# A change to a kernel

A Trainium2 kernel in raw Bass. Each change is traced through the code before it is run; then its result is given, and at the end why.

## The inputs

From the reference program:

~~~python
kernel_name = 'mk_lm_tower_d4_tok_ids512_r4_db50ca'
~~~

The reference program's inputs, by name, type and shape:

~~~text
x: int32 [16, 128]
L0_tok_token_emb_table: float32 [512, 120]
L0_tok_type_emb_table: float32 [5, 8]
L0_tok_ln_gamma: float32 [128]
L0_tok_ln_beta: float32 [128]
L0_attn_ln1_g: float32 [128]
L0_attn_ln1_b: float32 [128]
L0_attn_Wq: float32 [128, 128]
L0_attn_bq: float32 [128]
L0_attn_Wk: float32 [128, 128]
L0_attn_bk: float32 [128]
L0_attn_Wv: float32 [128, 128]
L0_attn_bv: float32 [128]
L0_attn_Wo: float32 [128, 128]
L0_attn_bo: float32 [128]
L0_attn_ln2_g: float32 [128]
L0_attn_ln2_b: float32 [128]
L0_attn_W1: float32 [128, 512]
L0_attn_b1: float32 [512]
L0_attn_W2: float32 [512, 128]
L0_attn_b2: float32 [128]
L0_ffn_Wr: float32 [128, 8]
L0_ffn_br: float32 [8]
L0_ffn_W1: float32 [8, 128, 512]
L0_ffn_b1: float32 [8, 512]
L0_ffn_W2: float32 [8, 512, 128]
L0_ffn_b2: float32 [8, 128]
L1_attn_Wq: float32 [256, 128]
L1_attn_Wk: float32 [256, 128]
L1_attn_Wv: float32 [256, 128]
L1_attn_Ww: float32 [256, 128]
L1_attn_Wbeta: float32 [8, 128]
L1_attn_bbeta: float32 [8]
L1_attn_Wg: float32 [8, 128]
L1_attn_bg: float32 [8]
L1_attn_Wo: float32 [128, 256]
L1_ffn_Wg: float32 [128, 32]
L1_ffn_W1: float32 [32, 128, 128]
L1_ffn_b1: float32 [32, 128]
L1_ffn_W2: float32 [32, 128, 128]
L1_ffn_b2: float32 [32, 128]
L2_attn_wq: float32 [128, 1024]
L2_attn_bq: float32 [1024]
L2_attn_wk: float32 [128, 1024]
L2_attn_bk: float32 [1024]
L2_attn_wv: float32 [128, 1024]
L2_attn_bv: float32 [1024]
L2_attn_score_w: float32 [256, 1]
L2_attn_score_b: float32 [1]
L2_attn_fc_w: float32 [1024, 128]
L2_attn_fc_b: float32 [128]
L2_attn_ln_g: float32 [128]
L2_attn_ln_b: float32 [128]
L2_ffn_Wr: float32 [128, 8]
L2_ffn_br: float32 [8]
L2_ffn_W1: float32 [8, 128, 128]
L2_ffn_b1: float32 [8, 128]
L2_ffn_W2: float32 [8, 128, 128]
L2_ffn_b2: float32 [8, 128]
L3_attn_Wqk: float32 [128, 256]
L3_attn_bqk: float32 [256]
L3_attn_lepe_w: float32 [128, 1, 3]
L3_attn_lepe_b: float32 [128]
L3_ffn_router_w: float32 [64, 128]
L3_ffn_bias_corr: float32 [64]
L3_ffn_Wg: float32 [64, 128, 160]
L3_ffn_Wu: float32 [64, 128, 160]
L3_ffn_Wd: float32 [64, 160, 128]
L3_ffn_sWg: float32 [128, 128]
L3_ffn_sWu: float32 [128, 128]
L3_ffn_sWd: float32 [128, 128]
~~~

## The kernel

This version passes the check below. Parts that the changes do not touch are left out, as marked.

~~~python
import math
from contextlib import ExitStack
import concourse.bass as bass
from concourse import mybir
f32 = mybir.dt.float32
f16 = mybir.dt.float16
i32 = mybir.dt.int32
u32 = mybir.dt.uint32
ALU = mybir.AluOpType
ACT = mybir.ActivationFunctionType
AX = mybir.AxisListType
T = 128
B = 16
# ... lines 14 to 16 left out
    def __init__(self, engine, sem, first=0):
        self.engine, self.sem, self.at = engine, sem, first
# ... lines 19 to 26 left out
    def sb(self, name, shape, dt=f32):
        return self.ctx.enter_context(self.nc.sbuf_tensor(name, shape, dt))
    def ps(self, name, shape, dt=f32):
        return self.ctx.enter_context(self.nc.psum_tensor(name, shape, dt))
    def sem(self, name):
        handle = self.nc.alloc_semaphore(name=name)
        Space.used.append(handle)
        return handle
# ... lines 35 to 47 left out
def sequences(engine, body, ahead=None, finish=None, count=B):
# ... lines 49 to 59 left out
def per_tile(row, tiles):
    return row.unsqueeze(1).to_broadcast([row.shape[0], tiles, row.shape[1]])
# ... lines 62 to 124 left out
        low = s.sb("low", [T, B])
        part = s.sb("part", [T, B, 8])
# ... lines 127 to 145 left out
            def _(g):
                g.wait_ge(ids_in, 16)
                for b in range(B):
                    g.indirect_dma_start(out=raw[:, b, 0:NTOK], out_offset=None, in_=W["L0_tok_token_emb_table"],
                                         in_offset=bass.IndirectOffsetOnAxis(ap=ids[:, b:b + 1], axis=0)
                                         ).then_inc(gathered, 16)
                K.fill(g, made)
# ... lines 153 to 175 left out
        self.ident = s.sb("ident", [T, T])
        self.ones = s.sb("ones", [T, T])
        self.up_to = s.sb("up_to", [T, T])
        self.before = s.sb("before", [T, T])
        self.after = s.sb("after", [T, T])
# ... lines 181 to 183 left out
        for m, op, base, sign in ((self.ident, ALU.is_equal, 0, 1), (self.up_to, ALU.is_ge, 0, 1),
                                  (self.before, ALU.is_gt, 0, 1), (self.after, ALU.is_gt, 0, -1)):
# ... lines 186 to 225 left out
def causal_linear_attention_block(nc, W, K, L0, xin, x2):
    HEADS, DH = 8, 16
    HALF = HEADS // 2
# ... lines 229 to 245 left out
        p_s = [s.ps(f"a0_p_s{a}", [T, HALF, T]) for a in range(2)]
        p_t, p_qk, p_v, p_n, p_at, p_o = (s.ps("a0_p_" + n, [T, 512]) for n in ("t", "qk", "v", "n", "at", "o"))
# ... lines 248 to 265 left out
                def queries(n, p, early):
                    g.wait_ge(qk_ready, n + 1)
                    if not early:
                        g.wait_ge(s_ps[1], n - 1)
                    spread(g, p, 1)
# ... lines 271 to 287 left out
                def low(n):
                    v.wait_ge(xb_ready, n + 1)
                    nc.vector.tensor_scalar(ex[:], xb[:], 0.0, None, ALU.min).then_inc(neg_ready, 1)
# ... lines 291 to 298 left out
                def values(n, p):
                    v.wait_ge(v_ps, n + 1)
                    nc.vector.tensor_tensor(v17[:, p, :, 0:DH], p_v[:, 0:D].rearrange("t (h d) -> t h d", h=HEADS),
                                            bv[:].rearrange("t (h d) -> t h d", h=HEADS), ALU.add).then_inc(v_ready, 1)
                def mask(b, a):
                    v.wait_ge(s_ps[a], b + 1)
                    nc.vector.tensor_tensor(sm[:, HALF * a:HALF * a + HALF], p_s[a][:], per_tile(K.up_to[:], HALF),
                                            ALU.mult).then_inc(sm_ready[a], 1)
                def finish(b):
                    v.wait_ge(o_ps, b + 1)
                    nc.vector.tensor_tensor(x2[:, b, :], xbo[:, b, :], p_o[:, 0:D], ALU.add).then_inc(x2_ready, 1)
# ... lines 310 to 344 left out
                def finish(b):
                    act.wait_ge(att_ps, b + 1)
                    nc.scalar.activation(att[:], p_at[:, 0:T], ACT.Copy).then_inc(att_ready, 1)
# ... lines 348 to 362 left out
                def project(n):
                    pe.wait_ge(h1t_ready, n + 1)
                    for k in range(2):
                        last = nc.tensor.matmul(p_qk[:, k * T:(k + 1) * T], wqk[:, k], h1t[:], start=True, stop=True)
                    last.then_inc(qk_ps, 1)
                def values(n, first):
                    if not first:
                        pe.wait_ge(v_ready, n)
                    nc.tensor.matmul(p_v[:, 0:D], h1t[:], wv[:], start=True, stop=True).then_inc(v_ps, 1)
# ... lines 372 to 388 left out
                def finish(b):
                    transpose_out(b)
                    project_out(b)
# ... lines 392 to 413 left out
def dense_ffn_block(nc, W, K, L0, x2):
    CH = 4
    with Space(nc) as s:
# ... lines 417 to 419 left out
        PAIRS = B // 2
# ... lines 421 to 426 left out
        hs_ready, t_ps, h2t_ready, h_ps, hid_ready, y_ps, y_done, base_ready = (s.sem("f_" + n) for n in (
            "hs_ready", "t_ps", "h2t_ready", "h_ps", "hid_ready", "y_ps", "y_done", "base_ready"))
# ... lines 429 to 446 left out
                def turn(b, p):
                    v.wait_ge(y_ps, b + 1)
                    nc.vector.tensor_tensor(K.h[:, bass.ds(2 * b, 2), :], K.h[:, bass.ds(2 * b, 2), :], p_y[p][:, 0:2],
                                            ALU.add).then_inc(y_done, 1)
# ... lines 451 to 518 left out
def router_logits_block(nc, name, K, xn, xn_dram, router, experts, logits, beside=None):
    Q = 4
    with Space(nc) as s:
# ... lines 522 to 526 left out
        t_ps, xt_ready, l_ps = (s.sem(name + "_" + n) for n in ("t_ps", "xt_ready", "l_ps"))
        with nc.Block() as block:
            @block.sync
            def _(sp):
                sp.dma_start(xn_dram.rearrange("(b t) c -> t b c", t=T), xn[:]).then_inc(router.stored, 16)
                if beside is not None:
                    beside(sp)
# ... lines 534 to 553 left out
            def _(act):
                for k in range(B // Q):
                    act.wait_ge(t_ps, k + 1)
                    nc.scalar.activation(xt[:, Q * k:Q * k + Q, :], p_t[k][:], ACT.Copy).then_inc(xt_ready, 1)
# ... lines 558 to 568 left out
def sort_block(nc, name, K, route, index, router, chosen=None, capacity=None, beside=None):
    E, P, NT = route.experts, route.picks, route.tiles
    COLS = B * E
    NB = max(1, COLS // 512)
    with Space(nc) as s:
# ... lines 574 to 579 left out
        mask = s.sb(name + "_mask", [T, B, E])
# ... lines 581 to 591 left out
        base = s.sb(name + "_base", [T, E])
# ... lines 593 to 601 left out
        lo = s.sb(name + "_lo", [T, B, P])
# ... lines 603 to 614 left out
            who_ps, own, filled = (s.sem(name + "_" + n) for n in (
                "consts", "mask_ready", "rank_ps", "cnt_ps", "col_ps", "col_ready", "cum_ps", "passed_ready",
                "te_ps", "cur_ready", "hots", "hots_used", "who_ps", "own", "filled"))
        with nc.Block() as block:
            @block.sync
            def _(sp):
                if beside is not None:
                    beside(sp)
                sp.wait_ge(router.stored, 16)
# ... lines 624 to 640 left out
            def _(v):
# ... lines 642 to 723 left out
                def turn(i, p):
# ... lines 725 to 738 left out
            def _(pe):
# ... lines 740 to 758 left out
                def turn(i, p):
                    for r in range(R):
                        if r % (R // 2) == 0:
                            pe.wait_ge(hots, 2 * i + r // (R // 2) + 1)
                        last = nc.tensor.matmul(p_who[:, 0:NT], low_hot[:, p, r], high_tok[:, p, r], start=False,
                                                stop=False)
                    last.then_inc(hots_used, 1)
# ... lines 766 to 779 left out
        w1, b1_t, _, _ = self.sources
# ... lines 781 to 783 left out
        _, _, w2, b2 = self.sources
# ... lines 785 to 789 left out
def expert_tiles_block(nc, name, K, route, xn_dram, o_dram, weights):
# ... lines 791 to 795 left out
    with Space(nc) as s:
# ... lines 797 to 806 left out
        w_ready, t_ps, xgt_ready, h_ps, hid_ready, o_ps, ob_ready = (
# ... lines 808 to 810 left out
        with nc.Block() as block:
# ... lines 812 to 823 left out
            def _(sp):
                for u in range(U):
                    sp.sem_inc(ob_ready[u], 1)
                def turn(i, p):
                    for half in range(U // 2):
                        pair = slice(2 * half, 2 * half + 2)
                        for u in (2 * half, 2 * half + 1):
                            sp.wait_ge(ob_ready[u], i + 2)
                        sp.dma_start(o_dram[bass.ds((U * i + 2 * half) * SLOTS, 2 * SLOTS), :].rearrange(
                            "(u p) c -> p u c", p=SLOTS), ob[:, pair, :]).then_inc(stored[half], 16)
# ... lines 834 to 837 left out
            def _(pe):
                pe.wait_ge(weights.loads, weights.count)
                def turn(i, p):
# ... lines 841 to 861 left out
            def _(act):
                def turn(i, p):
# ... lines 864 to 894 left out
def combine_block(nc, name, K, route, o_dram, n_seq, beside=None, gated=True):
    P = route.picks
# ... lines 897 to 947 left out
def top1_experts(nc, W, K, name, experts, chunks, soft_gate, weights=None):
# ... lines 949 to 951 left out
    with Space(nc) as s:
# ... lines 953 to 957 left out
        with Space(nc) as s2:
# ... lines 959 to 971 left out
            low = s2.sb(name + "_low", [T, B, experts])
# ... lines 973 to 976 left out
            with nc.Block() as block:
                @block.scalar
                def _(act):
                    if soft_gate:
                        act.wait_ge(low_ready, 1)
                        nc.scalar.activation(low[:], low[:], ACT.Exp).then_inc(exp_ready, 1)
                @block.vector
                def _(v):
                    chain = Own(v, own)
                    if soft_gate:
# ... lines 987 to 992 left out
                        values = low
                    else:
                        nc.vector.memset(route.gate[:], 1.0)
                        values = logits
# ... lines 997 to 1007 left out
def householder_attention(nc, W, K):
    NH, DH, PER, CK = 8, 32, 4, 32
    F = NH * DH
    PAIRS = B * NH
    diag_dram = nc.dram_tensor("a1_diag_dram", (T, PAIRS, CK), f32, kind="Internal").ap()
    inv_dram = nc.dram_tensor("a1_inv_dram", (PAIRS, T, CK), f32, kind="Internal").ap()
    with Space(nc) as s:
        wo = s.sb("a1_wo", [T, 2, D])
        kv = s.sb("a1_kv", [T, B, 2, F])
        wq = s.sb("a1_wq", [T, B, 2, F])
        bg = s.sb("a1_bg", [T, B, 2 * NH])
        ss = s.sb("a1_ss", [T, B, NH])
        wt = s.sb("a1_wt", [T, B, 4, T])
# ... lines 1021 to 1043 left out
def householder_projections(nc, K, xn, wkv, wwq, wbg, bbg, loads, kv, wq, bg, ss):
    NH, DH = 8, 32
    F = NH * DH
    with Space(nc) as s:
# ... lines 1048 to 1055 left out
        with nc.Block() as block:
            @block.gpsimd
            def _(g):
                for b in range(B):
                    g.wait_ge(w_done, b + 1)
                    if b >= 2:
                        g.wait_ge(ss_done, b - 1)
                    g.tensor_tensor(out=sq[:, b % 2], in0=wq[:, b, 0], in1=wq[:, b, 0], op=ALU.mult).then_inc(sq_ready, 1)
            @block.vector
            def _(v):
# ... lines 1066 to 1069 left out
                for b in range(B):
                    v.wait_ge(w_ps, b + 1)
                    nc.vector.tensor_copy(wq[:, b], p_wq[b % 2][:]).then_inc(w_done, 1)
# ... lines 1073 to 1077 left out
            def _(act):
                def transposed(b):
# ... lines 1080 to 1082 left out
                    nc.scalar.activation(xt[:, b % 2], p_t[b % 2][:, 0:T], ACT.Copy).then_inc(xt_ready, 1)
                transposed(0)
                for b in range(B):
# ... lines 1086 to 1088 left out
                    nc.scalar.activation(kv[:, b], p_kv[b % 2][:], ACT.Copy).then_inc(kv_done, 1)
            @block.tensor
            def _(pe):
                def transpose_in(b):
                    if b >= 2:
                        pe.wait_ge(xt_ready, b - 1)
                    nc.tensor.transpose(p_t[b % 2][:, 0:T], xn[:, b, :], K.ident[:]).then_inc(t_ps, 1)
# ... lines 1096 to 1108 left out
def diagonal_products(nc, K, wq, bg, ss, wt, diag_dram):
    NH, DH, PER, CK = 8, 32, 4, 32
    NC = T // CK
    with Space(nc) as s:
# ... lines 1113 to 1125 left out
        with nc.Block() as block:
# ... lines 1127 to 1136 left out
            def _(act):
                nc.scalar.activation(rw[:], ss[:], ACT.Sqrt).then_inc(norm_ready, 1)
                nc.scalar.activation(bg[:], bg[:], ACT.Exp, scale=-1.0).then_inc(exp_ready, 1)
                for b in range(B):
                    act.wait_ge(t_ps, b + 1)
                    nc.scalar.activation(wt[:, b], p_t[b % 2][:], ACT.Copy).then_inc(wt_ready, 1)
# ... lines 1143 to 1170 left out
            def _(pe):
                def transposes(b):
# ... lines 1173 to 1176 left out
                    for k in range(4):
                        rows = wq[:, b, 0] if k < 2 else bw[:, b % 2]
# ... lines 1179 to 1200 left out
            def _(sp):
                for i in range(B // 2):
                    sp.wait_ge(neg_ready, 2 * i + 2)
                    sp.dma_start(diag_dram[:, 2 * NH * i:2 * NH * i + 2 * NH],
                                 neg[:, 2 * i:2 * i + 2].rearrange("t u h c -> t (u h) c")).then_inc(stored, 16)
                sp.wait_ge(stored, 16 * (B // 2))
def invert_and_attend_ahead(nc, K, kv, wq, wt, diag_dram, inv_dram):
    NH, DH, PER, CK = 8, 32, 4, 32
    F = NH * DH
    NC = T // CK
    HALF = CK // 2
    with Space(nc) as s:
        low = s.sb("a1i_low", [T, NC, CK, CK])
# ... lines 1214 to 1218 left out
        p_s = s.ps("a1i_p_s", [T, PER, 512])
# ... lines 1220 to 1230 left out
        with nc.Block() as block:
            @block.sync
            def _(sp):
                sp.dma_start(low[:].rearrange("p n i j -> p (n i) j"), diag_dram.rearrange("t p c -> p t c")
                             ).then_inc(low_in, 16)
                sp.wait_ge(done, 1)
                sp.dma_start(inv_dram, inv[:].rearrange("p n k i -> p (n k) i")).then_inc(stored, 16)
                sp.wait_ge(stored, 16)
            @block.gpsimd
            def _(g):
                for n in range(NC):
                    g.affine_select(out=inv[:, n], in_=K.ones[:, 0:1].unsqueeze(2).to_broadcast([T, CK, CK]),
                                    compare_op=ALU.is_equal, fill=0.0, base=0, pattern=[[1, CK], [-1, CK]],
                                    channel_multiplier=0).then_inc(inv_made, 1)
                def masked(m, keep):
                    flat = m.rearrange("s r j t -> s (r j) t")
                    return g.affine_select(out=flat, in_=flat, compare_op=keep, fill=0.0, base=0,
                                           pattern=[[0, NH], [1, T]], channel_multiplier=-1)
                for b in range(B):
                    g.wait_ge(copied, 2 * b + 1)
                    masked(bm[:, b % 2], ALU.is_gt).then_inc(b_ready, 1)
# ... lines 1252 to 1254 left out
            def _(v):
                v.wait_ge(inv_made, NC)
# ... lines 1257 to 1266 left out
            def _(act):
                def turned(b):
                    act.wait_ge(t_ps, b + 1)
                    if b >= 2:
                        act.wait_ge(s_ps, b - 1)
                    nc.scalar.activation(wq[:, b, 1].rearrange("c (r t) -> c r t", r=2), p_t[0][:, 0:2], ACT.Copy)
                    nc.scalar.activation(kvt[:, b % 2], p_t[1][:], ACT.Copy).then_inc(t_ready, 1)
                def unmasked(b):
# ... lines 1275 to 1277 left out
                    for n, m in enumerate((bm, am)):
                        nc.scalar.activation(m[:, b % 2].rearrange("s r j t -> s j r t"),
                                             p_s[:, :, 2 * T * n:2 * T * n + 2 * T].rearrange("s j (r t) -> s j r t", r=2),
                                             ACT.Copy).then_inc(copied, 1)
                def applied(b):
                    act.wait_ge(r_ps, b + 1)
                    nc.scalar.activation(kv[:, b], p_r[b % 2][:], ACT.Copy).then_inc(r_done, 1)
                turned(0)
                for b in range(B):
                    unmasked(b)
                    if b + 1 < B:
                        turned(b + 1)
# ... lines 1290 to 1293 left out
            def _(pe):
                def transposes(b):
                    if b:
                        pe.wait_ge(t_ready, b)
                    for r in range(2):
                        nc.tensor.transpose(p_t[0][:, r], wq[:, b, 1, r * T:(r + 1) * T], K.ident[:])
                    for k in range(4):
                        last = nc.tensor.transpose(p_t[1][:, k], kv[:, b, k // 2, (k % 2) * T:(k % 2 + 1) * T], K.ident[:])
                    last.then_inc(t_ps, 1)
                def products(b):
# ... lines 1304 to 1306 left out
                    pe.nop(nofuse=True)
                    for r in range(2):
                        for j in range(PER):
                            d = slice(DH * j, DH * j + DH)
                            nc.tensor.matmul(p_s[:, j, r * T:(r + 1) * T], kvt[d, b % 2, 2 + r], wt[d, b, 2 + r],
                                             start=True, stop=True)
                    for r in range(2):
                        for j in range(PER):
                            d = slice(DH * j, DH * j + DH)
                            last = nc.tensor.matmul(p_s[:, j, (2 + r) * T:(3 + r) * T], kvt[d, b % 2, r],
                                                    wq[d, b, 1, r * T:(r + 1) * T], start=True, stop=True)
                    last.then_inc(s_ps, 1)
                def apply(b):
# ... lines 1320 to 1322 left out
                    pe.nop(nofuse=True)
                    for r in range(2):
                        for c in range(NC):
                            t = slice(CK * c, CK * c + CK)
                            for j in range(PER):
                                h = slice(DH * (PER * r + j), DH * (PER * r + j) + DH)
                                nc.tensor.matmul(p_r[b % 2][t, 0, h], bm[:, b % 2, r, j, t], kv[:, b, 0, h], start=True,
                                                 stop=True)
                    pe.wait_ge(a_ready, b + 1)
                    pe.nop(nofuse=True)
                    for r in range(2):
                        for j in range(PER):
                            h = slice(DH * (PER * r + j), DH * (PER * r + j) + DH)
                            last = nc.tensor.matmul(p_r[b % 2][DH * j:DH * j + DH, 1, r * T:(r + 1) * T], kv[:, b, 1, h],
                                                    am[:, b % 2, r, j], start=True, stop=True)
                    last.then_inc(r_ps, 1)
                transposes(0)
                products(0)
                transposes(1)
                for b in range(B):
                    if b + 1 < B:
                        products(b + 1)
                    if b + 2 < B:
                        transposes(b + 2)
                    apply(b)
def solve_and_attend(nc, K, wo, kv, wq, wt, inv_dram):
# ... lines 1349 to 1359 stand in the diff
        p_s = s.ps("a1s_p_s", [T, PER, 512])
# ... lines 1361 to 1536 stand in the diff
    REST = CAP - SLOTS
    assert 4 * REST == SLOTS
    NT = E + E // 4
    name = "L1_ffn"
    xn_dram = nc.dram_tensor(name + "_xn_dram", (NTOK, D), f32, kind="Internal").ap()
    o_dram = nc.dram_tensor(name + "_o_dram", (E * CAP, D), f32, kind="Internal").ap()
    with Space(nc) as s:
        route = Route(s, name, E, P, NT)
        weights = ExpertWeights(s, name, E, 1, W["L1_ffn_W1"], W["L1_ffn_b1_t"], W["L1_ffn_W2"], W["L1_ffn_b2"])
        xn = s.sb(name + "_xn", [T, B, D])
        router = RouterWeights(s, name + "_r", E, W["L1_ffn_Wg"])
        def first_loads(sp):
            router.load(sp)
            weights.load_first(sp)
        layer_norm_block(nc, name + "_ln", K.h, xn, beside=first_loads)
        with Space(nc) as s2:
            prob = s2.sb(name + "_prob", [T, B, E])
            router_logits_block(nc, name + "_r", K, xn, xn_dram, router, E, prob)
            index = s2.sb(name + "_index", [T, B, P])
            top = s2.sb(name + "_top", [T, B, 8])
            which = s2.sb(name + "_which", [T, B, 8], u32)
# ... lines 1558 to 1563 left out
                def _(act):
                    act.wait_ge(low_ready, 1)
                    nc.scalar.activation(prob[:], prob[:], ACT.Exp).then_inc(exp_ready, 1)
# ... lines 1567 to 1592 left out
        with nc.Block() as block:
            @block.vector
            def _(v):
# ... lines 1596 to 1598 left out
                chain.done(nc.vector.tensor_scalar(held[:], contrib[:], 1e-12, None, ALU.is_gt))
# ... lines 1600 to 1604 left out
def capacity_tiles_block(nc, name, K, route, xn_dram, o_dram, weights, rest):
# ... lines 1606 to 1610 left out
    with Space(nc) as s:
# ... lines 1612 to 1617 left out
        p_o = [s.ps(f"{name}_p_o{u}", [SLOTS, 4, D]) for u in range(U)]
        w_ready, t_ps, xgt_ready, h_ps, hid_ready, o_ps, ob_ready, stored = (
# ... lines 1620 to 1624 left out
        with nc.Block() as block:
# ... lines 1626 to 1640 left out
            def _(sp):
                def turn(i, p):
                    for u in range(U):
                        row = (U * i + u) * CAP
                        sp.wait_ge(ob_ready[u], i + 2)
                        sp.dma_start(o_dram[bass.ds(row, SLOTS), :], ob[:, u, 0, :]).then_inc(stored[u], 16)
                        sp.dma_start(o_dram[bass.ds(row + SLOTS, rest), :], ob[0:rest, u, 1, :]).then_inc(stored[u], 16)
# ... lines 1648 to 1651 left out
            def _(pe):
# ... lines 1653 to 1655 left out
                def turn(i, p):
                    pe.wait_ge(gathered[p][U], 8 * (i - p) + 16)
                    nc.tensor.transpose(p_t[0][:, SLOTS:2 * SLOTS], xg[:, p, U, :], K.ident[:])
                    for u in range(U):
                        pe.wait_ge(gathered[p][u], 8 * (i - p) + 16)
                        nc.tensor.transpose(p_t[u][:, 0:SLOTS], xg[:, p, u, :], K.ident[:]).then_inc(t_ps[u], 1)
                    for u in range(U):
# ... lines 1663 to 1665 left out
                        nc.tensor.matmul(p_t[u][:, 256:256 + CAP], w1b[:, p, u, :], xgt[:, u, :], start=True,
                                         stop=True).then_inc(h_ps[u], 1)
# ... lines 1668 to 1676 left out
            def _(act):
                act.wait_ge(weights.loads, weights.count)
                def turn(i, p):
                    for u in range(U):
                        act.wait_ge(t_ps[u], i + 3)
                        nc.scalar.activation(xgt[:, u, 0:SLOTS], p_t[u][:, 0:SLOTS], ACT.Copy).then_inc(xgt_ready[u], 1)
                        if u == 0:
                            nc.scalar.activation(xgt[:, :, SLOTS:CAP], p_t[0][:, SLOTS:2 * SLOTS].rearrange(
                                "c (u r) -> c u r", u=U), ACT.Copy).then_inc(rest_ready, 1)
                    for u in range(U):
                        act.wait_ge(h_ps[u], i + 1)
# ... lines 1688 to 1710 left out
def layer2_attention(nc, W, K):
    NH = 8
    with Space(nc) as s:
# ... lines 1714 to 1720 left out
        xs = s.sb("a2_xs", [D, B])
# ... lines 1722 to 1727 left out
        p_o = s.ps("a2_p_o", [T, 512])
        p_y = [s.ps(f"a2_p_y{n}", [T, 4, D]) for n in range(4)]
        loads, x_ps, xs_ready, v_ps, vs_ready, o_ps, at_ready, y_ps, pick_ready, base_ready, own = (
            s.sem("a2_" + n) for n in ("loads", "x_ps", "xs_ready", "v_ps", "vs_ready", "o_ps", "at_ready", "y_ps",
# ... lines 1732 to 1741 left out
        with nc.Block() as block:
            @block.gpsimd
            def _(g):
                g.wait_ge(loads, 96)
                g.tensor_tensor(out=y[:], in0=xn[:], in1=per_tile(fb[:], B), op=ALU.add).then_inc(base_ready, 1)
            @block.vector
            def _(v):
# ... lines 1749 to 1751 left out
                v.wait_ge(x_ps, 1)
                nc.vector.tensor_copy(xs[:], p_x[:, 0:B]).then_inc(xs_ready, 1)
                v.wait_ge(loads, 96)
                chain.done(nc.vector.tensor_scalar(bv[:], bv[:], float(T), None, ALU.mult))
                v.wait_ge(v_ps, 1)
                nc.vector.tensor_tensor(vs[:], vals, per_row(bv[:], B), ALU.add).then_inc(vs_ready, 1)
                v.wait_ge(o_ps, 1)
                nc.vector.tensor_copy(at_[:], p_o[0:B, 0:D]).then_inc(at_ready, 1)
# ... lines 1760 to 1765 left out
            def _(pe):
                for b in range(B):
                    last = nc.tensor.matmul(p_x[:, b:b + 1], xn[:, b], K.ones[:, 0:1], start=True, stop=True)
                last.then_inc(x_ps, 1)
# ... lines 1770 to 1773 left out
                last.then_inc(v_ps, 1)
# ... lines 1775 to 1787 left out
            def _(v):
                nc.vector.tensor_tensor(K.h[:], K.h[:], y[:], ALU.add).then_inc(own2, 1)
                v.wait_ge(own2, 1)
    end_of_layer(nc)
def rope_attention(nc, W, K, expert_loads):
    NH, DH = 16, 8
    PAIRS = B // 2
    with Space(nc) as s:
# ... lines 1796 to 1805 left out
        xs = s.sb("a3_xs", [T, 2, 2, D])
# ... lines 1807 to 1822 left out
        p_o = s.ps("a3_p_o", [T, 2, D])
# ... lines 1824 to 1843 left out
        with nc.Block() as block:
            @block.sync
            def _(sp):
                expert_loads(sp)
            @block.gpsimd
            def _(g):
                def tokens(n, p, early):
                    if not early:
                        g.wait_ge(kv_ps, n - 1)
                    g.tensor_copy(xs[:, p], xn[:, bass.ds(2 * n, 2), :]).then_inc(xs_ready, 1)
# ... lines 1854 to 1857 left out
                g.tensor_tensor(out=K.h[:], in0=K.h[:], in1=per_tile(lb[:], B), op=ALU.add).then_inc(base_ready, 1)
# ... lines 1859 to 1917 left out
            def _(act):
                def transposed(n, p):
                    act.wait_ge(xt_ps, n + 1)
                    nc.scalar.activation(xp[:, p, :, 1:T + 1], p_x[:, 0:2], ACT.Copy).then_inc(xp_ready, 1)
# ... lines 1922 to 1937 left out
            def _(pe):
# ... lines 1939 to 1943 left out
                def project(n, p):
                    pe.wait_ge(xp_ready, n + 1)
                    for u in range(2):
                        last = nc.tensor.matmul(p_q[:, u].rearrange("t n d -> t (n d)"), xp[:, p, u, 1:T + 1], wqk[:],
                                                start=True, stop=True)
                    last.then_inc(qk_ps, 1)
# ... lines 1950 to 1985 left out
        self.nc, self.W, self.K, self.xn = nc, W, K, xn
        self.wgu = s.sb(name + "_wgu", [D, 2, D])
        self.wd = s.sb(name + "_wd", [D, D])
        self.xs = s.sb(name + "_xs", [T, 2, D])
# ... lines 1990 to 1996 left out
            self.done = (s.sem(name + "_" + n) for n in ("loads", "xs_ready", "xt_ps", "xt_ready", "gu_ps", "sg_ready",
                                                         "hid_ready", "y_ps", "done"))
# ... lines 1999 to 2039 left out
def grouped_router_block(nc, name, W, K, xn, xn_dram, route, mask, scores, router, corr, corr_in):
    E, P, G, KEEP = route.experts, route.picks, 8, 4
    PER = E // G
# ... lines 2043 to 2049 left out
        marks_ready, exp_ready, own = (s.sem(name + "_" + n) for n in ("marks_ready", "exp_ready", "own"))
# ... lines 2051 to 2053 left out
            def _(g):
                for n in range(KEEP, G):
                    last = g.memset(marks[:, n:n + 1], -LOW * (n + 1))
                last.then_inc(marks_ready, 1)
            @block.scalar
            def _(act):
                nc.scalar.activation(scores[:], scores[:], ACT.Exp, scale=-1.0).then_inc(exp_ready, 1)
# ... lines 2061 to 2095 left out
def grouped_sort_block(nc, name, K, route, router, mask, scores, gate_dram, gates_stored, beside):
    E, P, NT = route.experts, route.picks, route.tiles
# ... lines 2098 to 2100 left out
    with Space(nc) as s:
# ... lines 2102 to 2114 left out
        base = s.sb(name + "_base", [T, E])
# ... lines 2116 to 2131 left out
            who_ps, own, scores_ready, total_ready, gate_ready = (s.sem(name + "_" + n) for n in (
                "consts", "mask_ready", "rank_ps", "cnt_ps", "col_ps", "col_ready", "cum_ps", "passed_ready",
                "te_ps", "cur_ready", "hots", "hots_used", "who_ps", "own", "scores_ready", "total_ready", "gate_ready"))
        with nc.Block() as block:
            @block.sync
            def _(sp):
                beside(sp)
                sp.wait_ge(gate_ready, 1)
                sp.dma_start(gate_dram.rearrange("(b t) e -> t b e", t=T), scores[:]).then_inc(gates_stored, 16)
                sp.wait_ge(router.stored, 16)
                sp.wait_ge(gates_stored, 16)
# ... lines 2143 to 2160 left out
            def _(v):
# ... lines 2162 to 2203 left out
                def turn(i, p):
# ... lines 2205 to 2218 left out
            def _(pe):
# ... lines 2220 to 2235 left out
                def turn(i, p):
                    for r in range(R):
                        if r % (R // 2) == 0:
                            pe.wait_ge(hots, 2 * i + r // (R // 2) + 1)
                        last = nc.tensor.matmul(p_who[:, 0:NT], low_hot[:, p, r], high_tok[:, p, r], start=False,
                                                stop=False)
                    last.then_inc(hots_used, 1)
                turns(pe, B * P // R, turn)
                nc.tensor.matmul(p_who[:, 0:NT], zeros_h[:], iota_h[:, 0:NT], start=False, stop=True).then_inc(who_ps, 1)
def gated_tiles_block(nc, name, W, K, route, xn_dram, o_dram, wgu, wd0, wd1, wgu_in, wd_in, H):
    E, NT = route.experts, route.tiles
    REST = H - T
# ... lines 2248 to 2251 left out
    with Space(nc) as s:
# ... lines 2253 to 2265 left out
        t_ps, xgt_ready, h_ps, sg_ready, hid_ready, ht_ps, ht_ready, o_ps, ob_ready = (
# ... lines 2267 to 2277 left out
        with nc.Block() as block:
# ... lines 2279 to 2291 left out
            def _(pe):
# ... lines 2293 to 2309 left out
                def down(t):
                    pe.wait_ge(rest_ready, t + 1)
                    pe.wait_ge(wd1_ready, t + 1)
                    for u in range(U):
                        part = slice(REST * u, REST * u + REST)
# ... lines 2315 to 2348 left out
            def _(act):
                experts = expert_registers(act)
                def rows(t):
# ... lines 2352 to 2358 left out
                def turned(t):
                    for u in range(U):
                        act.wait_ge(ht_ps[u], t + 1)
                        nc.scalar.activation(ht[:, u], p_t[u][:, 1], ACT.Copy).then_inc(ht_ready[u], 1)
                    act.wait_ge(rest_ps, t + 1)
                    nc.scalar.activation(rt[:], p_h[U - 1][:, OUT], ACT.Copy).then_inc(rest_ready, 1)
# ... lines 2365 to 2403 left out
                def outputs(t):
                    for u in range(U):
                        v.wait_ge(o_ps[u], t + 1)
                        if t:
                            v.wait_ge(stored[u // 2], 16 * t)
                        nc.vector.tensor_copy(ob[:, u, :], p_t[u][:, 3]).then_inc(ob_ready[u], 1)
# ... lines 2410 to 2440 left out
def grouped_experts(nc, W, K, weights):
    E, P, H = weights.E, 6, weights.H
# ... lines 2443 to 2474 left out
        K = Constants(nc, s)
# ... lines 2476 to 2497 left out
            def _(sp):
                sp.dma_start(out.rearrange("b t c -> t b c"), K.h[:]).then_inc(out_done, 16)
                sp.wait_ge(out_done, 16)
# ... lines 2501 to 2533 left out
~~~

## The check

Each version is built for the chip and then run in the instruction-level simulator with its race detector on. The run must end, and the outputs must be finite and agree with the reference within bounds. A version can fail by a data race, a semaphore race, a deadlock, NaN or inf, wrong values, a read of memory that it has not written, or a refusal by the build. The simulator fills memory that was never written with NaN and refuses most reads of bytes that still belong to an earlier tile.

## Change 1, to the kernel above

~~~diff
--- before.py
+++ after.py
@@ -1349,11 +1349,15 @@
     NH, DH, PER, CK = 8, 32, 4, 32
     NC = T // CK
     EARLY = T - CK
+    CHAINS = 2 * B
+    SLOTS_ = CHAINS + 2 * (NC - 1)
+    RING, LIVE, PART = 4, 8, 4
     with Space(nc) as s:
-        lo = s.sb("a1s_lo", [EARLY, 2, 2, PER, T])
-        xs = s.sb("a1s_xs", [T, 2, NH, CK])
-        rr = s.sb("a1s_rr", [T, 2, PER * DH])
-        uu = s.sb("a1s_uu", [T, 2, 2, PER * DH])
+        lo = s.sb("a1s_lo", [T, LIVE, PER, T])
+        uu = s.sb("a1s_uu", [T, LIVE, PER * DH])
+        xs = s.sb("a1s_xs", [T, RING, PER, T])
+        sk = s.sb("a1s_sk", [T, B + NC - 1, 2, PER * DH])
+        rr = s.sb("a1s_rr", [T, PER * DH])
         ut = s.sb("a1s_ut", [T, 2, T])
         cm = s.sb("a1s_cm", [T, PER, 2, T])
         ot = s.sb("a1s_ot", [T, 2, T])
@@ -1361,176 +1365,198 @@
         p_c = s.ps("a1s_p_c", [T, 2, 4, T])
         p_o = s.ps("a1s_p_o", [T, 4, T])
         p_h = s.ps("a1s_p_h", [T, 4, T])
-        l_ps, l_ready, ut_ps, ut_ready, c_ps, v_ps, ot_ready, h_ps, h_done = (s.sem("a1s_" + n) for n in (
-            "l_ps", "l_ready", "ut_ps", "ut_ready", "c_ps", "v_ps", "ot_ready", "h_ps", "h_done"))
-        e_ps, rr_ready, x_ps, uu_ready, cm_ready = ([s.sem(f"a1s_{n}{r}") for r in range(2)] for n in (
-            "e_ps", "rr_ready", "x_ps", "uu_ready", "cm_ready"))
-        x_in = [s.sem(f"a1s_x_in{p}") for p in range(2)]
+        edges, xs_zero, lo_zero, uu_zero, l_ps, l_copied, l_ready, e_ps, rr_ready, x_ps, uu_ready, ut_ps, ut_ready, c_ps, \
+            cm_ready, v_ps, ot_ready, h_ps, h_done = (s.sem("a1s_" + n) for n in (
+                "edges", "xs_zero", "lo_zero", "uu_zero", "l_ps", "l_copied", "l_ready", "e_ps", "rr_ready", "x_ps",
+                "uu_ready", "ut_ps", "ut_ready", "c_ps", "cm_ready", "v_ps", "ot_ready", "h_ps", "h_done"))
+        x_in = [s.sem(f"a1s_x_in{p}") for p in range(RING)]
+        sk_in = [s.sem(f"a1s_sk_in{p}") for p in range(B // PART)]
         def block_of(c):
             return slice(CK * c, CK * c + CK)
+        def blocks(i):
+            return [c for c in range(NC) if 0 <= i - 2 * c < CHAINS]
+        def loads_through(i):
+            return sum(len(blocks(k)) for k in range(i % RING, i + 1, RING))
         with nc.Block() as block:
             @block.sync
             def _(sp):
-                for n in range(B):
-                    if n >= 2:
-                        sp.wait_ge(x_ps[1], NC * (n - 1))
-                    sp.dma_start(xs[:, n % 2], inv_dram[NH * n:NH * n + NH].rearrange("p t c -> t p c")
-                                 ).then_inc(x_in[n % 2], 16)
+                def skewed(part):
+                    for c in range(NC):
+                        sp.dma_start(sk[block_of(c), PART * part + c:PART * part + c + PART],
+                                     kv[block_of(c), PART * part:PART * part + PART, 0].rearrange(
+                                         "p b (r n) -> p b r n", r=2)).then_inc(sk_in[part], 16)
+                def inverses(i):
+                    for c in blocks(i):
+                        first = PER * (i - 2 * c)
+                        sp.dma_start(xs[block_of(c), i % RING, :, block_of(c)],
+                                     inv_dram[first:first + PER, block_of(c)].rearrange("p t c -> t p c")
+                                     ).then_inc(x_in[i % RING], 16)
+                sp.wait_ge(xs_zero, 1)
+                for i in range(RING):
+                    inverses(i)
+                sp.wait_ge(edges, 1)
+                for part in range(B // PART):
+                    skewed(part)
+                for i in range(RING, SLOTS_):
+                    sp.wait_ge(x_ps, i - RING + 1)
+                    inverses(i)
+            @block.gpsimd
+            def _(g):
+                g.memset(sk[:, 0:NC - 1], 0.0)
+                g.memset(sk[:, B:B + NC - 1], 0.0).then_inc(edges, 1)
+                g.memset(lo[:, 0:2], 0.0)
+                g.memset(lo[:, 2:LIVE], 0.0).then_inc(lo_zero, 1)
+                for n in range(CHAINS):
+                    g.wait_ge(l_copied, n + 1)
+                    rows = lo[0:EARLY, n % LIVE, :, CK:T]
+                    g.affine_select(out=rows, in_=rows, compare_op=ALU.is_gt, fill=0.0, base=CK,
+                                    pattern=[[0, PER], [CK, NC - 1], [0, CK]], channel_multiplier=-1).then_inc(l_ready, 1)
             @block.vector
             def _(v):
-                def right_side(b, c, r):
-                    v.wait_ge(e_ps[r], (NC - 1) * b + c)
-                    nc.vector.tensor_tensor(rr[block_of(c), r], p_c[block_of(c), r, 0], kv[block_of(c), b, 0, r * T:(r + 1) * T],
-                                            ALU.add).then_inc(rr_ready[r], 1)
-                def mask(b, r):
-                    v.wait_ge(c_ps, b + 1)
-                    nc.vector.tensor_tensor(cm[:, :, r], p_s[:, :, (2 + r) * T:(3 + r) * T], per_tile(K.up_to[:], PER),
-                                            ALU.mult).then_inc(cm_ready[r], 1)
-                def outputs(b):
-                    v.wait_ge(v_ps, b + 1)
-                    nc.vector.tensor_tensor(ot[:].rearrange("c r t -> c (r t)"), p_o[:, 0:2].rearrange("c r t -> c (r t)"),
-                                            kv[:, b, 1], ALU.add).then_inc(ot_ready, 1)
+                def right_sides(i):
+                    if i < 2:
+                        part = 0
+                        v.wait_ge(sk_in[0], 16 * NC)
+                        if i:
+                            v.wait_ge(x_ps, i)
+                    else:
+                        v.wait_ge(e_ps, i - 1)
+                        part = min(i // 2, B - 1) // PART
+                        if i // 2 < B and i // 2 % PART == 0 and i % 2 == 0:
+                            v.wait_ge(sk_in[part], 16 * NC)
+                    nc.vector.tensor_tensor(rr[:], p_c[:, i % 2, 0], sk[:, i // 2, i % 2], ALU.add).then_inc(rr_ready, 1)
                 def finish(b):
                     v.wait_ge(h_ps, b + 1)
                     nc.vector.tensor_tensor(K.h[:, b, :], K.h[:, b, :], p_h[:, 0], ALU.add).then_inc(h_done, 1)
-                for b in range(B + 2):
-                    if 0 <= b - 2:
-                        outputs(b - 2)
-                    if b < B:
-                        for r in range(2):
-                            right_side(b, 1, r)
-                    if 0 <= b - 2:
-                        finish(b - 2)
-                    if 0 <= b - 1 < B:
-                        mask(b - 1, 0)
-                    if b < B:
-                        for r in range(2):
-                            right_side(b, 2, r)
-                    if 0 <= b - 1 < B:
-                        mask(b - 1, 1)
-                    if b < B:
-                        for r in range(2):
-                            right_side(b, 3, r)
+                def outputs(n):
+                    b, r = n // 2, n % 2
+                    v.wait_ge(v_ps, n + 1)
+                    nc.vector.tensor_tensor(ot[:, r], p_o[:, r], kv[:, b, 1, r * T:(r + 1) * T], ALU.add).then_inc(ot_ready, 1)
+                def mask(n):
+                    v.wait_ge(c_ps, n + 1)
+                    nc.vector.tensor_tensor(cm[:, :, n % 2], p_s[:, :, (2 + n % 2) * T:(3 + n % 2) * T],
+                                            per_tile(K.up_to[:], PER), ALU.mult).then_inc(cm_ready, 1)
+                nc.vector.memset(xs[:], 0.0).then_inc(xs_zero, 1)
+                nc.vector.memset(p_c[:, :, 0], 0.0)
+                nc.vector.memset(uu[:], 0.0).then_inc(uu_zero, 1)
+                v.wait_ge(uu_zero, 1)
+                for i in range(CHAINS + 9):
+                    if i < SLOTS_:
+                        right_sides(i)
+                    if i >= 10 and i % 2 == 0:
+                        finish((i - 10) // 2)
+                    if 0 <= i - 8 < CHAINS:
+                        outputs(i - 8)
+                    if 0 <= i - 7 < CHAINS:
+                        mask(i - 7)
             @block.scalar
             def _(act):
+                def turned(n):
+                    act.wait_ge(ut_ps, n + 1)
+                    nc.scalar.activation(ut[:, n % 2], p_o[:, 2 + n % 2], ACT.Copy, scale=-1.0).then_inc(ut_ready, 1)
                 def low(n):
                     act.wait_ge(l_ps, n + 1)
-                    nc.scalar.activation(lo[:, n % 2, :, :, CK:T].rearrange("s r j t -> s j r t"),
-                                         p_s[0:EARLY, :, 0:2 * T].rearrange("s j (r t) -> s j r t", r=2)[:, :, :, CK:T],
-                                         ACT.Copy, scale=-1.0).then_inc(l_ready, 1)
-                def solved(b, c):
-                    for r in range(2):
-                        act.wait_ge(x_ps[r], NC * b + c + 1)
-                        nc.scalar.activation(uu[block_of(c), b % 2, r], p_c[block_of(c), r, 1], ACT.Copy
-                                             ).then_inc(uu_ready[r], 1)
-                def turned(b):
-                    act.wait_ge(ut_ps, b + 1)
-                    nc.scalar.activation(ut[:], p_o[:, 2:4], ACT.Copy, scale=-1.0).then_inc(ut_ready, 1)
-                low(0)
-                for b in range(B + 1):
-                    if b < B:
-                        solved(b, 0)
-                    if b:
-                        turned(b - 1)
-                    if b < B:
-                        solved(b, 1)
-                        solved(b, 2)
-                        if b + 1 < B:
-                            low(b + 1)
-                        solved(b, 3)
+                    nc.scalar.activation(lo[0:EARLY, n % LIVE, :, CK:T], p_s[0:EARLY, :, n % 2 * T + CK:(n % 2 + 1) * T],
+                                         ACT.Copy, scale=-1.0).then_inc(l_copied, 1)
+                def solved(i):
+                    act.wait_ge(x_ps, i + 1)
+                    for c in reversed(blocks(i)):
+                        last = nc.scalar.activation(uu[block_of(c), (i - 2 * c) % LIVE], p_c[block_of(c), i % 2, 1],
+                                                    ACT.Copy)
+                    last.then_inc(uu_ready, 1)
+                act.wait_ge(lo_zero, 1)
+                act.wait_ge(uu_zero, 1)
+                for i in range(CHAINS + 7):
+                    if 0 <= i - 7:
+                        turned(i - 7)
+                    if i < CHAINS:
+                        low(i)
+                    if i < SLOTS_:
+                        solved(i)
             @block.tensor
             def _(pe):
-                def low(n):
+                def earlier(i):
+                    pe.wait_ge(uu_ready, i - 1)
+                    if i - 2 < CHAINS:
+                        pe.wait_ge(l_ready, i - 1)
+                    pe.nop(nofuse=True)
+                    for j in range(PER):
+                        for c in blocks(i):
+                            if c:
+                                n = (i - 2 * c) % LIVE
+                                last = nc.tensor.matmul(p_c[block_of(c), i % 2, 0, DH * j:DH * j + DH],
+                                                        lo[:, n, j, block_of(c)], uu[:, n, DH * j:DH * j + DH],
+                                                        start=True, stop=True)
+                    last.then_inc(e_ps, 1)
+                def solve(i):
+                    pe.wait_ge(x_in[i % RING], 16 * loads_through(i))
+                    pe.wait_ge(rr_ready, i + 1)
+                    if i >= 2:
+                        pe.wait_ge(uu_ready, i - 1)
+                    pe.nop(nofuse=True)
+                    for j in range(PER):
+                        last = nc.tensor.matmul(p_c[:, i % 2, 1, DH * j:DH * j + DH], xs[:, i % RING, j],
+                                                rr[:, DH * j:DH * j + DH], start=True, stop=True)
+                    last.then_inc(x_ps, 1)
+                def turn(n):
+                    pe.wait_ge(uu_ready, n + 7)
                     if n >= 2:
-                        for r in range(2):
-                            pe.wait_ge(cm_ready[r], n - 1)
-                    pe.nop(nofuse=True)
-                    for r in range(2):
-                        for j in range(PER):
-                            d = slice(DH * j, DH * j + DH)
-                            last = nc.tensor.matmul(p_s[0:EARLY, j, r * T + CK:(r + 1) * T], wt[d, n, r, 0:EARLY],
-                                                    wt[d, n, 2 + r, CK:T], start=True, stop=True)
-                    last.then_inc(l_ps, 1)
-                def earlier(b, c):
-                    if c == 1:
-                        pe.wait_ge(l_ready, b + 1)
-                    for r in range(2):
-                        pe.wait_ge(uu_ready[r], NC * b + c)
-                        pe.nop(nofuse=True)
-                        for j in range(PER):
-                            last = nc.tensor.matmul(p_c[block_of(c), r, 0, DH * j:DH * j + DH], lo[0:CK * c, b % 2, r, j, block_of(c)],
-                                                    uu[0:CK * c, b % 2, r, DH * j:DH * j + DH], start=True, stop=True)
-                        last.then_inc(e_ps[r], 1)
-                def solve(b, c):
-                    t = block_of(c)
-                    for r in range(2):
-                        if c == 0:
-                            pe.wait_ge(x_in[b % 2], 16 * (b // 2) + 16)
-                            if b:
-                                pe.wait_ge(uu_ready[r], NC * b)
-                        else:
-                            pe.wait_ge(rr_ready[r], (NC - 1) * b + c)
-                        pe.nop(nofuse=True)
-                        for j in range(PER):
-                            h = slice(DH * (PER * r + j), DH * (PER * r + j) + DH)
-                            right = rr[t, r, DH * j:DH * j + DH] if c else kv[t, b, 0, h]
-                            last = nc.tensor.matmul(p_c[t, r, 1, DH * j:DH * j + DH], xs[t, b % 2, PER * r + j], right,
-                                                    start=True, stop=True)
-                        last.then_inc(x_ps[r], 1)
-                def turn(b):
-                    if b:
-                        pe.wait_ge(ot_ready, b)
-                    for r in range(2):
-                        pe.wait_ge(uu_ready[r], NC * b + NC)
-                        last = nc.tensor.transpose(p_o[:, 2 + r], uu[:, b % 2, r], K.ident[:])
-                    last.then_inc(ut_ps, 1)
-                def queries(b):
-                    pe.wait_ge(ut_ready, b + 1)
-                    pe.nop(nofuse=True)
-                    for r in range(2):
-                        for j in range(PER):
-                            d = slice(DH * j, DH * j + DH)
-                            last = nc.tensor.matmul(p_s[:, j, (2 + r) * T:(3 + r) * T], ut[d, r],
-                                                    wq[d, b, 1, r * T:(r + 1) * T], start=True, stop=True)
-                    last.then_inc(c_ps, 1)
-                def values(b):
-                    for r in range(2):
-                        pe.wait_ge(cm_ready[r], b + 1)
-                        pe.nop(nofuse=True)
-                        for j in range(PER):
-                            h = slice(DH * (PER * r + j), DH * (PER * r + j) + DH)
-                            last = nc.tensor.matmul(p_o[DH * j:DH * j + DH, r], wq[:, b, 0, h], cm[:, j, r], start=True,
-                                                    stop=True)
-                    last.then_inc(v_ps, 1)
+                        pe.wait_ge(ot_ready, n - 1)
+                    nc.tensor.transpose(p_o[:, 2 + n % 2], uu[:, n % LIVE], K.ident[:]).then_inc(ut_ps, 1)
                 def project(b):
-                    pe.wait_ge(ot_ready, b + 1)
+                    pe.wait_ge(ot_ready, 2 * b + 2)
                     if b:
                         pe.wait_ge(h_done, b)
                     for r in range(2):
                         last = nc.tensor.matmul(p_h[:, 0], ot[:, r], wo[:, r], start=r == 0, stop=r == 1)
                     last.then_inc(h_ps, 1)
-                low(0)
-                for b in range(B + 2):
-                    if b < B:
-                        solve(b, 0)
-                    if 0 <= b - 1 < B:
-                        turn(b - 1)
-                    if 0 <= b - 2:
-                        project(b - 2)
-                    if b < B:
-                        earlier(b, 1)
-                        solve(b, 1)
-                    if 0 <= b - 1 < B:
-                        queries(b - 1)
-                    if b < B:
-                        earlier(b, 2)
-                        solve(b, 2)
-                        earlier(b, 3)
-                        if b + 1 < B:
-                            low(b + 1)
-                        solve(b, 3)
-                    if 0 <= b - 1 < B:
-                        values(b - 1)
+                def low(n):
+                    b, r = n // 2, n % 2
+                    if n >= 8:
+                        pe.wait_ge(cm_ready, n - 7)
+                    pe.nop(nofuse=True)
+                    for j in range(PER):
+                        d = slice(DH * j, DH * j + DH)
+                        last = nc.tensor.matmul(p_s[0:EARLY, j, r * T + CK:(r + 1) * T], wt[d, b, r, 0:EARLY],
+                                                wt[d, b, 2 + r, CK:T], start=True, stop=True)
+                    last.then_inc(l_ps, 1)
+                def values(n):
+                    b, r = n // 2, n % 2
+                    pe.wait_ge(cm_ready, n + 1)
+                    if n + 1 < CHAINS:
+                        pe.wait_ge(ut_ready, n + 2)
+                    pe.nop(nofuse=True)
+                    for j in range(PER):
+                        h = slice(DH * (PER * r + j), DH * (PER * r + j) + DH)
+                        last = nc.tensor.matmul(p_o[DH * j:DH * j + DH, r], wq[:, b, 0, h], cm[:, j, r], start=True,
+                                                stop=True)
+                    last.then_inc(v_ps, 1)
+                def queries(n):
+                    b, r = n // 2, n % 2
+                    pe.wait_ge(ut_ready, n + 1)
+                    if n + 7 < CHAINS:
+                        pe.wait_ge(l_copied, n + 8)
+                    pe.nop(nofuse=True)
+                    for j in range(PER):
+                        d = slice(DH * j, DH * j + DH)
+                        last = nc.tensor.matmul(p_s[:, j, (2 + r) * T:(3 + r) * T], ut[d, r],
+                                                wq[d, b, 1, r * T:(r + 1) * T], start=True, stop=True)
+                    last.then_inc(c_ps, 1)
+                for i in range(CHAINS + 9):
+                    if 2 <= i < SLOTS_:
+                        earlier(i)
+                    if 0 <= i - 7 < CHAINS:
+                        turn(i - 7)
+                    if i >= 10 and i % 2 == 0:
+                        project((i - 10) // 2)
+                    if i < CHAINS:
+                        low(i)
+                    if 0 <= i - 8 < CHAINS:
+                        values(i - 8)
+                    if 0 <= i - 7 < CHAINS:
+                        queries(i - 7)
+                    if i < SLOTS_:
+                        solve(i)
 def capacity_experts(nc, W, K):
     E, P = 32, 2
     CAP = math.ceil(1.25 * NTOK * P / E)
~~~

### Trace

1. Hunks in the diff's order.
 - Buffers: `lo` becomes [T,8,4,128], `uu` [T,8,128], `xs` [T,4,4,128]; `sk` [T,19,2,128] is new; `rr` shrinks.
 - PSUM tensors are unchanged: `p_s` (4 banks, one per j), `p_c` (2), `p_o` (1), `p_h` (1).
 - Semaphores: 19 scalar ones, `x_in` ×4, `sk_in` ×4.
 - Sync: inverse loads into block-diagonal `xs`, and skewed copies of `kv` into `sk`.
 - GpSimd (new): memsets of `sk` edges and `lo`, and one `affine_select` per chain.
 - Vector, scalar and tensor: rewritten as 38 slots over 32 chains n = 2b+r; slot i works block c of chain i-2c.

2. Space. PSUM stays at 8 banks. SBUF here is 16+4+8+19+0.5+1+4+1 = 53.5 KiB. Beside `kv`, `wq`, `wt` (32 KiB each), `K.h` (8 KiB) and small tensors this is far below 208 KiB.

3. Is `sk` fully written before use? Part p, block c fills columns 4p+c to 4p+c+3, so block c covers c to c+15. The holes lie in 0:3 and 16:19, both zeroed before `edges`, which `sp` awaits. `right_sides(0)` waits `sk_in[0]` for 64 = 4 DMAs × 16. Parts 1, 2, 3 are awaited at i=8, 16, 24, and part p writes no column below 4p. Column i//2 in block c is batch i//2-c, as needed. Closed by `v.wait_ge(sk_in[part], 16 * NC)`.

4. Are the `xs` loads counted correctly? blocks(0)=[0], blocks(4)=[0,1,2], so `loads_through(4)` is 4 and the wait is 64. Ring slot 0 is refilled after `x_ps` ≥ 1, so no later load can help meet the slot-0 wait of 16. Off-diagonal zeros are ordered by `xs_zero` through the DMA. The last slot, 37, has only c=3, chain 31. Closed.

5. `p_c` and `rr`. Vector zeroes `p_c[:, :, 0]` and waits `uu_zero` from a later memset before reading. `earlier(i)` waits `uu_ready` ≥ i-1, so `solved(i-2)` has left bank i%2. `right_sides(i)` waits `e_ps` ≥ i-1, which is `earlier(i)`, itself after `solve(i-1)` in PE order, so `rr` is free; at i=1 the wait on `x_ps` does this. `solve(i)` waits `rr_ready` ≥ i+1. The next writer of that bank is `earlier(i+2)`. The Skill's PSUM page says matmuls complete in program order. Stale blocks in the tail stay finite, and `solved` copies only `blocks(i)`. This bank pair is ordered.

6. Could full-height contraction pick up wrong or unwritten data? The select keeps 32-p+32k > 0, that is p < 32(k+1), exactly the rows before block k+1. Rows 96:128 and `uu` start as zero. `solved(i-1)` may run beside `earlier(i)` but touches the other parity of chain, so another `uu` slot. Chain n overwrites `uu[n%8]` after `solve(n)`, later than `turn(n-8)` at iteration n-1. Values close.

7. Is the `affine_select` legal? `rows` has free dims 4 × 96 and the pattern has 4 × 3 × 32; both count 384. The Trainium skill does not say whether the dims must match. This stays an uncertainty, not a finding.

8. `p_o` is one bank used by three engines. `turn(n)` waits `ot_ready` ≥ n-1 (outputs n-2 done), and `values(n-2)` one iteration before waited `ut_ready` ≥ n. `values(n-1)` waits `ut_ready` ≥ n+1. `turned(n+1)` follows `turn(n+1)`, which awaited `outputs(n-1)`. At the start, `queries(0)` waits `ut_ready` 1 before `turn(1)`. The whole bank is ordered, not just the columns.

9. `p_s`: every user touches all four banks. PE `low(n)` writes `p_s[0:EARLY, j, r * T + CK:(r + 1) * T]`; ACT `low(n)` reads the same half. PE `low(n+1)` then writes the other half of the same banks and the same three quadrants. What holds PE `low(i)` until ACT `low(i-1)` has finished reading?
 - i ≥ 8: `queries(i-8)` in iteration i-1 waits `l_copied` ≥ i. Ordered. Masks are ordered by `cm_ready` ≥ i-7.
 - i = 7: `turn(0)` waits `uu_ready` ≥ 7, so `solved(6)`, which follows ACT `low(6)`. Ordered.
 - i = 1: `low(1)` has no semaphore wait, since `if n >= 8` is false, and `earlier` starts at i=2. Before it stands `solve(0)`, waiting `x_in[0]` and `rr_ready` 1; neither comes from ACT. ACT `low(0)` waits `lo_zero`, `uu_zero` and `l_ps` 1. Nothing orders the two.
 - i = 2 to 6: `earlier(i)` waits `uu_ready` ≥ i-1 (`solved(i-2)`) and `l_ready` ≥ i-1 (copies 0 to i-2). ACT issues `low(i-1)` only after `solved(i-2)`. `solve(i-1)` rests on vector and DMA. So copy i-1 is unordered with PE `low(i)`.

10. Can they meet in time? For i=3, ACT finishes `solved(1)` and goes at once to `low(2)`, 384 elements, roughly half a microsecond. The same `uu_ready` = 2 lets PE pass `earlier(3)`, once the select for chain 1 is done; four short matmuls later PE writes `low(3)`. That lies within or near the copy. The bytes differ (r=0 read, r=1 written) but bank and quadrants are the same. The Skill's PSUM page says such a TensorE write against a ScalarE read raises a collision even at disjoint columns, and that banks must be guarded by semaphore, not by address. The finding stands for i=1 to 6.

11. Deadlock check. In iteration i, PE needs ACT `turned(i-7)` and `low(i)`, both before ACT needs `x_ps` i+1. Vector does `right_sides(i)` first, needing only `earlier(i)`. `project(b)` at i=2b+10 needs outputs of iteration i-1. The tail wait `uu_ready` n+7 peaks at 38 = SLOTS_. Final `finish(15)` is at i=40, inside 41. No cycle.

12. `lo`, `ut`, `cm`, `ot` reuse. ACT `low(n)` follows PE `low(n)` after `earlier(n-2)` of the old chain; `turned(n)` follows `queries(n-2)`; `mask(n)` follows `values(n-2)`; `outputs(2b+2)` follows `finish(b)` on the same queue. All close.

13. Weighing. Arithmetic, counts and progress hold. The fault is the start-up window of `p_s`: PE `low(1)` to `low(6)` against the ACT copy one chain earlier, unguarded in the same bank and quadrants. The forecast is a PSUM bank conflict early in this block. The remaining doubts are whether the accesses overlap on the simulated schedule and the select's pattern shape.

Verdict before the run: it fails with a data race (chance of passing: 33 in 100).

### Result

The version failed with a data race.

~~~text
PsumBankConflict: PSUM bank conflict (core 0): PE WRITE(a1s_p_s) and the earlier Activation READ(a1s_p_s) both use PSUM bank 0, partitions 0-31, and nothing orders them: the earlier instruction is Activation instruction #417 and engine PE is only synchronized with Activation instructions through #416.
Prior Instruction I-6490 : ACT Activation wait:S[a1s_l_ps]>=1 out=[dt.float32@a1s_lo_set+32:[[4096, 96], [128, 4], [1, 96]]] in=[dt.float32@a1s_p_s_set+32:[[2048, 96], [512, 4], [1, 96]], 0, -1, 0] func=ActivationFunctionType.Copy  update:S[a1s_l_copied]++1
Current Instruction I-6798 :  PE Matmult out=[dt.float32@a1s_p_s_set+160:[[2048, 96], [1, 96]]] in=[dt.float32@a1_wt_set+416:[[8192, 32], [1, 96]], dt.float32@a1_wt_set+128:[[8192, 32], [1, 96]]] start_tensor_calc=True stop_tensor_calc=True tile_size=(32, 128) tile_position=(0, 0) 
~~~

## Trying a fix

Step 9 found this fault. The current PE matmult is j = 0 of `low(1)`, writing bank 0 at column 160; the prior ACT #417 is the copy in `low(0)`. PE is synchronized only through #416, so PE `low(n)` must wait for `l_copied` >= n.

~~~diff
--- before.py
+++ after.py
@@ -1513,4 +1513,6 @@
                 def low(n):
                     b, r = n // 2, n % 2
+                    if n:
+                        pe.wait_ge(l_copied, n)
                     if n >= 8:
                         pe.wait_ge(cm_ready, n - 7)
~~~

PE `low(n)` now starts after ACT copies 0 to n-1, which closes chains 1 to 6; from chain 7 on the wait repeats an order already held. ACT `low(n-1)` needs PE work only through iteration n-1, so no cycle arises, and the next increment of `l_copied` comes after the wait. The end of `p_o` also holds, as `mask(31)` follows `outputs(30)`. A hidden numeric or shape fault is the remaining risk. Chance of passing: 87 in 100.

The patched version passed the check.

The run confirms that the added wait closes the reported conflict and that the whole change passes the check; the patched version was not run on a chip. The patch cures the fault. It gives up some overlap: PE `low(n)`, for n = 1 to 6, can no longer write its half of `p_s` while the scalar copy of chain n-1 reads the other half, and `solve(n)` behind it is held too. The printed code shows no second place to mend.

## Why change 1 failed

The rule, from the message and the PSUM page of the Trainium skill: accesses of two engines to one bank and quadrant need an order, even at disjoint columns. By that page an overlap on a chip raises `PSUM_COLLISION` and can corrupt the read; whether these accesses meet in time on a chip was not measured.

In the old loop one `low` wrote both halves, and `earlier(b, 1)` waited `l_ready` ≥ b+1 before `low(b + 1)`.

The trace in hindsight. The forecast was right, and the i = 1 case of step 9 decided it; its range 1 to 6 recounts correctly. Two claims are false. Step 9 says that `solve(i-1)` "rests on vector and DMA"; from i = 3 on it also waits `uu_ready` ≥ i-2, which the scalar engine raises. That wait reaches only `solved(i-3)`, so the gap stands. Step 11 says that `right_sides(i)` comes first, "needing only `earlier(i)`"; slots 0 and 1 need no `earlier`, slot 0 waits `sk_in[0]`, slot 1 also `x_ps` ≥ 1, and slots 8, 16 and 24 add an `sk_in` wait. The no-deadlock finding survives, and the passing run bears it out. The results settle two doubts: the message asks for an order, not a timed overlap, so the timing doubt of steps 10 and 13 did not matter; and the select of step 7, unchanged in the patched version, is accepted by this build and simulator.

To carry over. When a change splits a PSUM producer into parts that share a bank and quadrant, check that each part's first trips are ordered, by a direct wait or through other waits, after the other engine's read of the previous part. Disjoint columns do not separate them, and steady-state waits may start only several trips later.
